# A change to a kernel

A Trainium2 kernel in raw Bass. Each change is traced through the code before it is run; then its result is given, and at the end why.

## The inputs

From the reference program:

~~~python
kernel_name = 'mk_prb_d1_jaxref_r8_91c94c'
~~~

The reference program's inputs, by name, type and shape:

~~~text
L0_attn_x: float32 [8, 512, 128]
L0_attn_Wq: float32 [128, 512]
L0_attn_Wk: float32 [128, 512]
L0_attn_Wv: float32 [128, 512]
L0_attn_Wa: float32 [128, 512]
L0_attn_ba: float32 [512]
L0_attn_Wo: float32 [512, 128]
L0_attn_gamma: float32 [128]
L0_attn_beta: float32 [128]
L0_ffn_Wqkv: float32 [6, 128, 3072]
L0_ffn_q_scale: float32 [6, 64]
L0_ffn_k_scale: float32 [6, 64]
L0_ffn_Wo: float32 [6, 1024, 128]
L0_ffn_ln_g: float32 [6, 128]
L0_ffn_ln_b: float32 [6, 128]
L0_ffn_W1: float32 [6, 128, 682]
L0_ffn_b1: float32 [6, 682]
L0_ffn_W2: float32 [6, 341, 128]
L0_ffn_b2: float32 [6, 128]
~~~

## The kernel

This version passes the check below. Parts that the changes do not touch are left out, as marked.

~~~python
import concourse.bass as bass
from concourse import mybir
from contextlib import ExitStack
F32 = mybir.dt.float32
BF16 = mybir.dt.bfloat16
ALU = mybir.AluOpType
ACT = mybir.ActivationFunctionType
AX_X = mybir.AxisListType.X
SEQS, T, D = 8, 512, 128
P = 128
BLKS = T // P
LN_EPS = 1e-5
NORM_MIN2 = 1e-24
RH, RD = 8, 64
RHP = RH // 2
RI = RH * RD
LEVELS = 7
HALF = P // 2
DEPTH, AH, AD, WIN = 6, 16, 64, 32
AI = AH * AD
AHP = AH // 2
GROUPS = 2
GH = AH // GROUPS
# ... lines 24 to 29 stand in the diff
MASKED = -1e30
class Counted:
    def __init__(self, sem, per):
        self.sem, self.per = sem, per
    def upto(self, turn, n):
        return turn * self.per + n
def settle(engine, sem):
    engine.sem_inc(sem, 1)
def wait_for(engine, counted, turn, n):
    if isinstance(turn, int) and counted.upto(turn, n) <= 0:
        return
    engine.wait_ge(counted.sem, counted.upto(turn, n))
class Parts:
    def __init__(self, attention, before, ffn, ffn_end):
        self.attention, self.before, self.ffn, self.ffn_end = attention, before, ffn, ffn_end
        self.next = attention
    def has(self, unit):
        return self.attention if unit >= 0 else self.before
def bcast(ap, axis, n):
    ap = ap.unsqueeze(axis)
    shape = list(ap.shape)
    shape[axis] = n
    return ap.to_broadcast(shape)
def build(nc, a):
    with ExitStack() as ctx:
        def sb(name, shape, dt=F32):
            return ctx.enter_context(nc.sbuf_tensor(name, shape, dt))
        xst = sb("xst", [P, SEQS, T])
        acc = sb("acc", [P, SEQS, T])
# ... lines 59 to 62 left out
def recurrence(nc, a, xst, acc, ident):
    ctx = ExitStack()
    with ctx:
        def sb(name, shape, dt=F32):
            return ctx.enter_context(nc.sbuf_tensor("r_" + name, shape, dt))
        def sig(name, per=1):
            return Counted(ctx.enter_context(nc.semaphore("r_" + name)), per)
# ... lines 70 to 89 left out
        zeros = sb("zeros", [P, T], BF16)
        xnT = pair("xnT", [P, T])
        Q = pair("Q", [P, RHP, T + 4])
        K = pair("K", [P, RHP, T])
        Vc = pair("Vc", [P, BLKS, RI])
        decay = [sb(f"decay{i}", [P, RHP, T >> i]) for i in range(LEVELS + 1)]
# ... lines 96 to 103 left out
        S = sb("S", [P, RHP, BLKS + 1, RD])
        oT = sb("oT", [P, RHP, T + 4])
        pb = [ctx.enter_context(nc.psum_tensor(f"r_p{i}", [P, T], F32)) for i in range(6)]
        po, pv, pm = pb[0:4], pb[4], pb[5]
        pscores = ctx.enter_context(nc.psum_tensor("r_pscores", [P, 2, T], F32))
# ... lines 109 to 125 left out
        k_out = sig("k_out", BLKS)
        vproj = sig("vproj", BLKS)
        v_out = sig("v_out", BLKS)
# ... lines 129 to 147 left out
        settled = sig("settled", 0)
# ... lines 149 to 174 left out
        def _(sp):
# ... lines 176 to 178 left out
            assert LOADED == 16 * len(loads)
# ... lines 180 to 185 left out
        def _(dve):
# ... lines 187 to 201 left out
            NORM_STEPS = 3 * BLKS + 2
            def moments(b, src, mv_, which):
                for i in range(BLKS):
                    chained(nc.vector.bn_stats(stats[:, i, :], src[:, i, :]), front_steps, b, which * NORM_STEPS + 2 * i + 1)
                    settle(dve, settled.sem)
                    chained(nc.vector.bn_aggr(mv_[:, i, :], stats[:, i, :]), front_steps, b, which * NORM_STEPS + 2 * i + 2)
                nc.vector.tensor_scalar(var[:, which, :], mv_[:, :, 1], LN_EPS, None, ALU.add).then_inc(var_ready.sem, 1)
            def normalise(b, src, mv_, out, which):
                dve.wait_ge(r0_ready.sem, r0_ready.upto(b, which + 1))
                at = which * NORM_STEPS + 2 * BLKS
                refine(b, at, BLKS, var[:, which, :], rstd[:, 0:BLKS])
                for i in range(BLKS):
                    step = nc.vector.tensor_scalar(out[:, i, :], src[:, i, :], mv_[:, i, 0:1], rstd[:, i:i + 1],
                                                   ALU.subtract, ALU.mult)
                    if i < BLKS - 1:
                        chained(step, front_steps, b, at + 3 + i + 1)
# ... lines 218 to 248 left out
            def level(b, parity, k):
                lv, hp = divmod(k, RHP)
                h = 1 << lv
                if k == 0:
                    dve.wait_ge(proj_out.sem, proj_out.upto(b, 2 * RHP))
                    dve.wait_ge(k_out.sem, k_out.upto(b, BLKS))
# ... lines 255 to 264 left out
                q_right, k_left = halves(Q[parity][:, hp, 0:T], h, 1), halves(K[parity][:, hp, :], h, 0)
# ... lines 266 to 293 left out
        def _(act):
# ... lines 295 to 300 left out
            def front(b, parity, k):
# ... lines 302 to 307 left out
                if k in TURN_AT:
                    which = TURN_AT[k]
                    act.wait_ge(turned.sem, turned.upto(b, which + 1))
                    if which == 0:
                        nc.scalar.copy(xst[:, one, :], pm[:].unsqueeze(1)).then_inc(turned_out.sem, 1)
# ... lines 313 to 315 left out
                    else:
                        nc.scalar.copy(acc[:, one, :], pm[:].unsqueeze(1)).then_inc(turned_out.sem, 1)
# ... lines 318 to 323 left out
                if k in KTURN_AT:
                    i = KTURN_AT[k]
                    act.wait_ge(kturned.sem, kturned.upto(b, i + 1))
                    nc.scalar.copy(K[parity][:, :, i * P:(i + 1) * P],
                                   pm[:].rearrange("p (h t) -> p h t", t=P)).then_inc(k_out.sem, 1)
                if k in Q_AT:
                    hp = Q_AT[k]
                    act.wait_ge(proj.sem, proj.upto(b, hp + 1))
                    nc.scalar.copy(Q[parity][:, hp, 1:T + 1], pm[:]).then_inc(proj_out.sem, 1)
                if k in LAST_AT:
                    i = LAST_AT[k]
                    act.wait_ge(vproj.sem, vproj.upto(b, i + 1))
                    nc.scalar.copy(Vc[parity][:, i, :], pv[:]).then_inc(v_out.sem, 1)
                    act.wait_ge(proj.sem, proj.upto(b, RHP + i + 1))
                    nc.scalar.activation(decay[0][:, i, :], pm[:], ACT.Sigmoid, bias=ba[:, i:i + 1]).then_inc(proj_out.sem, 1)
            def keep_left_values(b, lv, cp):
# ... lines 340 to 342 left out
                nc.scalar.copy(Vl[:, lv % 2, cp, :], pv[:]).then_inc(vl_out.sem, 1)
            def pack(b, parity, k):
# ... lines 345 to 349 left out
                nc.scalar.copy(Kl[:, k % 2, :].rearrange("p (m r) -> p m r", r=h),
                               halves(K[parity][:, hp, :], h, 0)).then_inc(packed.sem, 1)
            def level(b, parity, k):
                lv, hp = divmod(k, RHP)
                if k == 0:
                    act.wait_ge(k_out.sem, k_out.upto(b, BLKS))
# ... lines 356 to 363 left out
            def end(b, parity, more):
                for hp in range(RHP):
                    act.wait_ge(kd_turned.sem, kd_turned.upto(b, hp + 1))
                    wait_for(act, ds_ready, b, hp - 1)
                    nc.scalar.copy(Kd[:, hp % 2, :, :].rearrange("p c k -> p (c k)"),
                                   (pv if hp % 2 == 0 else pm)[:]).then_inc(kd_out.sem, 1)
                for hp in range(RHP):
                    act.wait_ge(o_ready.sem, o_ready.upto(b, hp + 1))
                    nc.scalar.copy(oT[:, hp, 0:T], po[hp][:]).then_inc(o_out.sem, 1)
                nc.scalar.copy(oT[:, :, T:T + 1], pm[:, 0:RHP].unsqueeze(2)).then_inc(o_out.sem, 1)
            sequences(act, front, level, end)
        @block.gpsimd
        def _(pool):
            def nothing(b, parity, k):
                pass
            def level(b, parity, k):
# ... lines 380 to 385 left out
                settle(pool, settled.sem)
# ... lines 387 to 390 left out
        def _(pe):
            pe.wait_ge(loaded.sem, LOADED)
            pe.wait_ge(set_up.sem, 1)
            mm = nc.tensor.matmul
            def front(b, parity, k):
                x = xnT[parity]
                if k in TURN_AT:
# ... lines 398 to 401 left out
                    for i in range(BLKS):
                        last = nc.tensor.transpose(pm[:, i * P:(i + 1) * P], (xh, xh2, xsum)[which][:, i, :], ident[:])
                    last.then_inc(turned.sem, 1)
                if k in KPROJ_AT:
                    i = KPROJ_AT[k]
                    if i:
                        pe.wait_ge(k_out.sem, k_out.upto(b, i))
                    else:
                        pe.wait_ge(turned_out.sem, turned_out.upto(b, 3))
                    mm(pm[:], x[:, i * P:(i + 1) * P], wk[:], start=True, stop=True).then_inc(kproj.sem, 1)
                if k in KTURN_AT:
                    i = KTURN_AT[k]
                    pe.wait_ge(knormed.sem, knormed.upto(b, i + 1))
                    for hp in range(RHP):
                        last = nc.tensor.transpose(pm[:, hp * P:(hp + 1) * P], ktok[:, hp * P:(hp + 1) * P], ident[:])
                    last.then_inc(kturned.sem, 1)
                if k in Q_AT:
# ... lines 419 to 421 left out
                    else:
                        pe.wait_ge(k_out.sem, k_out.upto(b, BLKS))
                    mm(pm[:], wq[:, hp * P:(hp + 1) * P], x[:], start=True, stop=True).then_inc(proj.sem, 1)
                if k in LAST_AT:
                    i = LAST_AT[k]
                    if i:
                        pe.wait_ge(v_out.sem, v_out.upto(b, i))
                    else:
                        wait_for(pe, vl_out, b, 0)
                    mm(pv[:], x[:, i * P:(i + 1) * P], wv[:], start=True, stop=True).then_inc(vproj.sem, 1)
                    pe.wait_ge(proj_out.sem, proj_out.upto(b, RHP + i))
                    mm(pm[:], wa[:, i * P:(i + 1) * P], x[:], start=True, stop=True).then_inc(proj.sem, 1)
            def left_values(b, lv, cp):
# ... lines 435 to 437 left out
                mm(pv[:], xleft[:, lv % 2, cp, :], wv[:], start=True, stop=True).then_inc(vl_proj.sem, 1)
            def gather(b, k):
                lv, hp = divmod(k, RHP)
                h = 1 << lv
                if lv == 0:
# ... lines 443 to 445 left out
                    mm(po[hp][:], zeros[:, 0:P], zeros[:], start=True, stop=False, skip_group_check=True)
                pe.wait_ge(masked.sem, masked.upto(b, 2 * (k + 1)))
                pe.wait_ge(vl_out.sem, vl_out.upto(b, 2 * (lv + 1)))
                settle(pe, settled.sem)
                for cp in range(2):
                    for e in range(2):
                        out = halves(po[hp][RD * e:RD * e + RD, 2 * P * cp:2 * P * (cp + 1)], h, 1)
                        head = 2 * hp + e
                        last = mm(out, Vl[:, lv % 2, cp, head * RD:(head + 1) * RD],
                                  PM[:, k % 2, e, cp, :].rearrange("p (m r) -> p m r", r=h),
                                  start=False, stop=False, skip_group_check=True)
                last.then_inc(summed.sem, 1)
            def level(b, parity, k):
                lv, hp = divmod(k, RHP)
                h = 1 << lv
                if k == 0:
                    pe.wait_ge(v_out.sem, v_out.upto(b, BLKS))
# ... lines 463 to 470 left out
                for e in range(2):
                    wait_for(pe, masked, b, 2 * (k - 1) + e + 1)
                    settle(pe, settled.sem)
                    rows = slice(RD * e, RD * e + RD)
                    for c in range(BLKS):
                        left = Kl[rows, k % 2, HALF * c:HALF * (c + 1)]
                        right = halves(Q[parity][rows, hp, P * c:P * (c + 1)], h, 1)
                        col, at = HALF * (c // 2), HALF * (c % 2)
                        last = mm(pscores[at:at + HALF, e, col:col + HALF], left, right, start=True, stop=True,
                                  skip_group_check=True)
                    last.then_inc(scored.sem, 1)
# ... lines 482 to 485 left out
            def turn_keys(b, parity, hp):
                bank = pv if hp % 2 == 0 else pm
                if hp >= 2:
                    pe.wait_ge(kd_out.sem, kd_out.upto(b, hp - 1))
                for c in range(BLKS):
                    last = nc.tensor.transpose(bank[:, P * c:P * (c + 1)], K[parity][:, hp, P * c:P * (c + 1)], ident[:])
                last.then_inc(kd_turned.sem, 1)
            def end(b, parity, more):
# ... lines 494 to 496 left out
                pe.wait_ge(v_out.sem, v_out.upto(b + 1 if more else b, BLKS))
# ... lines 498 to 500 left out
                for hp in range(RHP):
                    pe.wait_ge(kd_out.sem, kd_out.upto(b, hp + 1))
                    pe.wait_ge(v_out.sem, v_out.upto(b, BLKS))
                    if hp >= 2:
                        pe.wait_ge(state_ready.sem, state_ready.upto(b, hp - 1))
                    settle(pe, settled.sem)
                    for c in range(BLKS):
                        for e in range(2):
                            head = 2 * hp + e
                            last = mm(psc[hp % 2][RD * e:RD * e + RD, RD * c:RD * (c + 1)],
# ... lines 511 to 513 left out
                    last.then_inc(ds_ready.sem, 1)
# ... lines 515 to 517 left out
                for hp in range(RHP):
                    pe.wait_ge(state_ready.sem, state_ready.upto(b, hp + 1))
                    settle(pe, settled.sem)
                    for e in range(2):
                        rows = slice(RD * e, RD * e + RD)
                        for c in range(1, BLKS):
                            mm(po[hp][rows, P * c:P * (c + 1)], S[rows, hp, c, :], Q[parity][rows, hp, P * c:P * (c + 1)],
                               start=False, stop=(c == BLKS - 1), skip_group_check=True)
                        last = mm(pm[rows, hp:hp + 1], S[rows, hp, BLKS, :], Q[parity][rows, hp, T:T + 1],
                                  start=True, stop=True, skip_group_check=True)
                    last.then_inc(o_ready.sem, 1)
                pe.wait_ge(o_out.sem, o_out.upto(b, RHP + 1))
                for hp in range(RHP):
                    last = mm(po[3][:], wo[:, hp, :], oT[:, hp, 1:T + 1], start=(hp == 0), stop=(hp == RHP - 1))
                last.then_inc(y_ready.sem, 1)
            sequences(pe, front, level, end)
def layers(nc, a, xst, ident):
    ctx = ExitStack()
    with ctx:
        def sb(name, shape, dt=F32):
            return ctx.enter_context(nc.sbuf_tensor("l_" + name, shape, dt))
        def sig(name, per=1):
            return Counted(ctx.enter_context(nc.semaphore("l_" + name)), per)
        wqkv = sb("wqkv", [P, 3 * AI])
        wo = sb("wo", [P, AHP, D])
        w1 = sb("w1", [P, 2 * FF])
        w2 = sb("w2", [P, 3, D])
        vecs = sb("vecs", [P, 9])
        b1, b2, ln_g, ln_b = vecs[:, 0:6], vecs[:, 6:7], vecs[:, 7:8], vecs[:, 8:9]
        qk_rows = sb("qk_rows", [P, DEPTH, 2, AD])
        cos_base = sb("cos_base", [P, 2, BLKS, AD])
        sin_base = sb("sin_base", [P, 2, BLKS, AD])
        cos_t = sb("cos_t", [P, 2, BLKS, AD])
        sin_t = sb("sin_t", [P, 2, BLKS, AD])
        mask_f = sb("mask_f", [P, 2, GH * 2 * WIN])
        mask = sb("mask", [P, 2, GH * 2 * WIN], BF16)
        ident_b = sb("ident_b", [P, P], BF16)
        xs = sb("xs", [P, WIN + T])
        sq = sb("sq", [P, 2, GH * AD])
        ssq, n2, lnv, r0, rr, nt = (sb(n, [P, 2 * GH]) for n in ("ssq", "n2", "lnv", "r0", "rr", "nt"))
        qn = sb("qn", [P, 2, GH * AD])
# ... lines 559 to 565 stand in the diff
        pr = sb("pr", [P, 2, GH * 2 * WIN])
        prT = sb("prT", [P, GHP, P])
        on = sb("on", [P, GH * AD])
        oT = sb("oT", [P, AHP, T])
        x1 = sb("x1", [P, T])
        xs1 = sb("xs1", [P, T])
        stats = sb("stats", [P, BLKS, 6])
        mv = sb("mv", [P, BLKS, 2])
        fn2, flnv, fr0, frr, fnt = (sb(n, [P, BLKS]) for n in ("fn2", "flnv", "fr0", "frr", "fnt"))
        xh = sb("xh", [P, BLKS, P])
        xnT = sb("xnT", [P, T])
        gpre = sb("gpre", [P, 3, T])
        gl = sb("gl", [P, 3, T])
        hid = sb("hid", [P, 3, T])
        pqk = ctx.enter_context(nc.psum_tensor("l_pqk", [P, 2, T], F32))
        pta, ptb, ps, po, pv, pf = (ctx.enter_context(nc.psum_tensor(f"l_p{i}", [P, T], F32)) for i in range(6))
        c_ready = sig("c_ready", 0)
        w_ready = sig("w_ready", 0)
        consts = sig("consts", 0)
        settled = sig("settled", 0)
        att_ok = sig("att_ok")
        ffn_ok = sig("ffn_ok")
        tables = sig("tables", 6)
        tables_ok = sig("tables_ok")
        x_out = sig("x_out")
        xs_ready = sig("xs_ready", 2)
        qk_proj = sig("qk_proj", UNITS)
        squared = sig("squared", UNITS)
        ssq_ready = sig("ssq_ready", UNITS)
        n2_ready = sig("n2_ready", UNITS)
        ln_ready = sig("ln_ready", UNITS)
        r0_ready = sig("r0_ready", UNITS)
        refined = sig("refined", 3 * UNITS)
        qn_ready = sig("qn_ready", UNITS)
        cosed = sig("cosed", UNITS)
        rotated = sig("rotated", 4 * UNITS)
# ... lines 602 to 609 stand in the diff
        exped = sig("exped", UNITS)
        sums = sig("sums", 2 * UNITS)
        p_turned = sig("p_turned", UNITS)
        p_out = sig("p_out", UNITS)
        weighed = sig("weighed", 2 * UNITS)
        o_normed = sig("o_normed", UNITS)
        o_turned = sig("o_turned", UNITS)
        o_out = sig("o_out", UNITS)
        y_ready = sig("y_ready")
        x1_ready = sig("x1_ready")
        xs1_ready = sig("xs1_ready", 2)
        x1_turned = sig("x1_turned")
        ln_steps = sig("ln_steps", 2 * BLKS + 3 + BLKS - 1)
        fn2_ready, fln_ready, fr0_ready = sig("fn2_ready"), sig("fln_ready"), sig("fr0_ready")
        xh_ready = sig("xh_ready")
        xh_turned = sig("xh_turned")
        xn_ready = sig("xn_ready")
        up = sig("up", 6)
        g_out = sig("g_out", 3)
        gelued = sig("gelued", 2)
        hid_ready = sig("hid_ready", 3)
        down = sig("down")
# ... lines 632 to 643 left out
        def _(sp):
# ... lines 645 to 653 left out
            def attention_weights(row):
                cols = 3 * AI // 3
                return [(wqkv[:, i * cols:(i + 1) * cols].unsqueeze(1),
                         a["L0_ffn_Wqkv"][row, :, i * cols:(i + 1) * cols].rearrange("l p n -> p l n")) for i in range(3)]
# ... lines 658 to 668 left out
                sp.wait_ge(x_out.sem, (l + 1) * SEQS)
                load(l, ffn_weights)
                sp.wait_ge(w_ready.sem, (l + 1) * (A_DMA + F_DMA))
                sp.sem_inc(ffn_ok.sem, SEQS)
            layer(0)
            if DEPTH > 1:
                with sp.Fori(1, DEPTH) as l:
                    sp.wait_ge(v_proj.sem, l * SEQS * v_proj.per)
                    layer(l)
        @block.gpsimd
        def _(pool):
            pool.wait_ge(c_ready.sem, 80)
            def make_tables(l):
                row = bass.ds(l, 1)
                for j in range(2):
                    nc.gpsimd.tensor_tensor(cos_t[:, j, :, :], cos_base[:, j, :, :],
                                            qk_rows[:, row, j, :].to_broadcast([P, BLKS, AD]),
                                            ALU.mult).then_inc(tables.sem, 1)
                    for lo, hi in ((slice(0, 32), slice(32, 64)), (slice(32, 64), slice(0, 32))):
                        nc.gpsimd.tensor_tensor(sin_t[:, j, :, lo], sin_base[:, j, :, lo],
                                                qk_rows[:, row, j, hi].to_broadcast([P, BLKS, 32]),
                                                ALU.mult).then_inc(tables.sem, 1)
                pool.wait_ge(tables.sem, tables.upto(l, 6))
                pool.sem_inc(tables_ok.sem, SEQS)
            def rotate(it):
                for u in range(UNITS):
                    m = u // GROUPS
                    pool.wait_ge(qn_ready.sem, qn_ready.upto(it, u + 1))
                    wait_for(pool, roped, it, u)
                    for j in range(2):
                        src = qn[:, j, :].rearrange("p (h d) -> p h d", d=AD)
                        dst = t2[:, j, :].rearrange("p (h d) -> p h d", d=AD)
                        for lo, hi in ((slice(0, 32), slice(32, 64)), (slice(32, 64), slice(0, 32))):
                            nc.gpsimd.tensor_tensor(dst[:, :, lo], src[:, :, hi], bcast(sin_t[:, j, m, lo], 1, GH),
                                                    ALU.mult).then_inc(rotated.sem, 1)
            make_tables(0)
            rotate(0)
            if SEQS > 1:
                with pool.Fori(1, SEQS) as it:
                    rotate(it)
            if DEPTH > 1:
                with pool.Fori(1, DEPTH) as l:
                    pool.wait_ge(roped.sem, l * SEQS * roped.per)
                    make_tables(l)
                    settle(pool, settled.sem)
                    with pool.Fori(0, SEQS) as b:
                        rotate(l * SEQS + b)
        @block.vector
        def _(dve):
            def chained(instruction, signal, turn, n):
                instruction.then_inc(signal.sem, 1)
                wait_for(dve, signal, turn, n)
            def refine(tmp, x, guess, out, signal, turn, n):
                chained(nc.vector.tensor_tensor(tmp, guess, guess, ALU.mult), signal, turn, n + 1)
                chained(nc.vector.scalar_tensor_tensor(tmp, x, -0.5, tmp, ALU.mult, ALU.mult), signal, turn, n + 2)
# ... lines 724 to 730 stand in the diff
            dve.wait_ge(consts.sem, 1)
            dve.sem_inc(x_out.sem, SEQS)
            nc.vector.tensor_copy(xs[0:64, WIN:].unsqueeze(1), xst[0:64, 0:1, :]).then_inc(xs_ready.sem, 1)
            def body(it, parts):
                def next_stream():
                    dve.wait_ge(v_proj.sem, v_proj.upto(it, v_proj.per))
                    dve.wait_ge(x_out.sem, it + 2)
                    nc.vector.tensor_copy(xs[0:64, WIN:].unsqueeze(1), xst[0:64, slot(it + 1), :]).then_inc(xs_ready.sem, 1)
                def softmax_begin(u):
                    dve.wait_ge(scored.sem, scored.upto(it, 2 * u + 2))
                    scores = ps[:].rearrange("p (h k) -> p h k", k=2 * WIN)
                    chained(nc.vector.reduce_max(mx[:], scores, axis=AX_X), max_ready, it, u + 1)
                    wait_for(dve, exped, it, u)
                    nc.vector.tensor_tensor(sim[:].rearrange("p (h k) -> p h k", k=2 * WIN), scores,
                                            bcast(mx[:], 2, 2 * WIN), ALU.subtract).then_inc(sim_ready.sem, 1)
                def softmax_sum(u):
                    dve.wait_ge(exped.sem, exped.upto(it, u + 1))
                    chained(nc.vector.reduce_sum(rs[:, u % 2, :], pr[:, u % 2, :].rearrange("p (h k) -> p h k", k=2 * WIN),
                                                 axis=AX_X), sums, it, 2 * u + 1)
                    chained(nc.vector.reciprocal(rinv[:, u % 2, :], rs[:, u % 2, :]), sums, it, 2 * u + 2)
                def norms(u):
# ... lines 752 to 782 left out
                def moments(j):
                    dve.wait_ge(x1_turned.sem, x1_turned.upto(j, 1))
                    for i in range(BLKS):
                        chained(nc.vector.bn_stats(stats[:, i, :], pf[:, i * P:(i + 1) * P]), ln_steps, j, 2 * i + 1)
                        settle(dve, settled.sem)
# ... lines 788 to 810 left out
                for s in range(UNITS):
                    if parts.has(s - 3):
                        normalise_out(s - 3)
                    if parts.has(s - 2):
                        softmax_sum(s - 2)
                    if parts.has(s):
# ... lines 817 to 821 left out
                    if parts.has(s):
# ... lines 823 to 825 left out
                    if s == UNITS - 1 and parts.next:
                        next_stream()
                    if parts.has(s - 1):
                        softmax_begin(s - 1)
                    if parts.has(s):
                        rope_end(s)
                    if s == 0 and parts.ffn_end:
                        hidden(it - 2, 1)
                    if s == 1 and parts.ffn_end:
                        stream_out(it - 2)
                    if s == 3 and parts.ffn:
                        residual(it - 1)
                    if s == 4 and parts.ffn:
                        moments(it - 1)
            turns(dve, body)
        @block.scalar
        def _(act):
            act.wait_ge(consts.sem, 1)
            nc.scalar.copy(xs[64:128, WIN + 1:].unsqueeze(1), xst[64:128, 0:1, 0:T - 1]).then_inc(xs_ready.sem, 1)
            def body(it, parts):
                nc.scalar.preload_act_table_set("natural_log_exp_and_others")
                def keep_square(u):
                    act.wait_ge(qk_proj.sem, qk_proj.upto(it, u + 1))
                    nc.scalar.activation(sq[:], pqk[:], ACT.Square).then_inc(squared.sem, 1)
                def keep_q(u):
                    act.wait_ge(q_turned.sem, q_turned.upto(it, u + 1))
                    nc.scalar.copy(qT[:].rearrange("p h t -> p (h t)"), pta[:]).then_inc(q_out.sem, 1)
# ... lines 853 to 868 stand in the diff
                def keep_o(u):
                    m, g = divmod(u % UNITS, GROUPS)
                    act.wait_ge(o_turned.sem, o_turned.upto(it, u + 1))
                    nc.scalar.copy(oT[:, g * GHP:(g + 1) * GHP, m * P:(m + 1) * P],
                                   ptb[:].rearrange("p (h t) -> p h t", t=P)).then_inc(o_out.sem, 1)
                def exponentials(u):
                    act.wait_ge(sim_ready.sem, sim_ready.upto(it, u + 1))
                    wait_for(act, p_turned, it, u - 1)
                    wait_for(act, sums, it, 2 * (u - 1))
                    nc.scalar.activation(pr[:, u % 2, :], sim[:], ACT.Exp, scale=QK_SCALE).then_inc(exped.sem, 1)
                def next_stream():
                    act.wait_ge(v_proj.sem, v_proj.upto(it, v_proj.per))
                    act.wait_ge(x_out.sem, it + 2)
                    nc.scalar.copy(xs[64:128, WIN + 1:].unsqueeze(1), xst[64:128, slot(it + 1), 0:T - 1]).then_inc(xs_ready.sem, 1)
                def shift(j):
                    act.wait_ge(x1_ready.sem, x1_ready.upto(j, 1))
                    nc.scalar.copy(xs1[0:64, :], x1[0:64, :]).then_inc(xs1_ready.sem, 1)
                    nc.scalar.copy(xs1[64:128, 1:T], x1[64:128, 0:T - 1]).then_inc(xs1_ready.sem, 1)
                def guess_std(j):
                    act.wait_ge(fn2_ready.sem, fn2_ready.upto(j, 1))
                    nc.scalar.activation(flnv[:], fn2[:], ACT.Ln).then_inc(fln_ready.sem, 1)
                    act.wait_ge(fln_ready.sem, fln_ready.upto(j, 1))
                    nc.scalar.activation(fr0[:], flnv[:], ACT.Exp, scale=-0.5).then_inc(fr0_ready.sem, 1)
                def keep_normed(j):
                    act.wait_ge(xh_turned.sem, xh_turned.upto(j, 1))
                    nc.scalar.activation(xnT[:], pf[:], ACT.Identity, bias=ln_b[:, 0:1], scale=ln_g[:, 0:1]).then_inc(xn_ready.sem, 1)
                def keep_gate(j, i):
                    n = FT[i][1]
                    act.wait_ge(up.sem, up.upto(j, i + 1))
                    nc.scalar.activation(gpre[0:n, i, :], pf[0:n, :], ACT.Identity, bias=b1[0:n, 3 + i:4 + i]).then_inc(g_out.sem, 1)
                def gelu(j):
                    n = FT[2][1]
                    act.wait_ge(g_out.sem, g_out.upto(j, 3))
                    nc.scalar.activation(gl[:, 0:2, :], gpre[:, 0:2, :], ACT.Gelu).then_inc(gelued.sem, 1)
                    nc.scalar.activation(gl[0:n, 2, :], gpre[0:n, 2, :], ACT.Gelu).then_inc(gelued.sem, 1)
                for s in range(UNITS):
                    if parts.has(s):
                        keep_square(s)
                    if parts.has(s - 1):
                        keep_q(s - 1)
# ... lines 909 to 923 stand in the diff
                        next_stream()
                    if parts.has(s - 1):
                        exponentials(s - 1)
                    if s == 3 and parts.ffn:
                        shift(it - 1)
                    if s == 4 and parts.ffn:
                        guess_std(it - 1)
                    if s == 5 and parts.ffn:
                        keep_normed(it - 1)
                    if s == 6 and parts.ffn:
                        keep_gate(it - 1, 1)
                    if s == 7 and parts.ffn:
                        gelu(it - 1)
            turns(act, body)
        @block.tensor
        def _(pe):
            mm = nc.tensor.matmul
            pe.wait_ge(consts.sem, 1)
            def body(it, parts):
                def project(u):
                    m, g = divmod(u, GROUPS)
                    if u == 0:
# ... lines 946 to 948 left out
                    for j in range(2):
                        at = j * AI + g * GH * AD
                        last = mm(pqk[:, j, :], xs[:, WIN + m * P:WIN + (m + 1) * P], wqkv[:, at:at + GH * AD],
                                  start=True, stop=True)
                    last.then_inc(qk_proj.sem, 1)
                def turn(bank, src, done):
                    for i in range(GHP):
                        last = nc.tensor.transpose(bank[:, i * P:(i + 1) * P], src[:, i * P:(i + 1) * P], ident[:])
                    last.then_inc(done.sem, 1)
                def turn_q(u):
                    pe.wait_ge(roped.sem, roped.upto(it, u + 1))
                    wait_for(pe, p_out, it, u - 1)
                    turn(pta, t1[:, 0, :], q_turned)
                def turn_k(u):
                    wait_for(pe, o_out, it, u - 2)
                    turn(ptb, t1[:, 1, :], k_turned)
                def turn_p(u):
                    pe.wait_ge(exped.sem, exped.upto(it, u + 1))
                    if parts.has(u + 1):
                        pe.wait_ge(q_out.sem, q_out.upto(it, u + 2))
                    else:
                        wait_for(pe, p_out, it, u)
                    turn(pta, pr[:, u % 2, :], p_turned)
                def turn_o(u):
                    pe.wait_ge(o_normed.sem, o_normed.upto(it, u + 1))
                    if parts.has(u + 2):
                        pe.wait_ge(k_out.sem, k_out.upto(it, u + 3))
# ... lines 976 to 987 stand in the diff
                    m, g = divmod(u % UNITS, GROUPS)
                    if e == 0:
                        pe.wait_ge(q_out.sem, q_out.upto(it, u + 1))
                        pe.wait_ge(k_out.sem, k_out.upto(it, u + 1))
                        wait_for(pe, sim_ready, it, u)
                        mm(ps[:], ident_b[:], mask[:, 0 if m == 0 else 1, :], start=True, stop=False, skip_group_check=True)
                    else:
                        pe.wait_ge(scored.sem, scored.upto(it, 2 * u + 1))
                        settle(pe, settled.sem)
# ... lines 997 to 1006 stand in the diff
                    m, g = divmod(u % UNITS, GROUPS)
                    if e == 0:
# ... lines 1009 to 1014 stand in the diff
                    rows = slice(64 * e, 64 * e + 64)
                    for h in range(e, GH, 2):
                        hp = g * GHP + h // 2
                        for w in range(WPB):
                            last = mm(po[WIN * w:WIN * (w + 1), AD * h:AD * (h + 1)],
                                      prT[rows, h // 2, WIN * w:WIN * (w + 1)],
                                      V[rows, m % 2, w, AD * hp:AD * (hp + 1)],
                                      start=True, stop=True, skip_group_check=True)
                    last.then_inc(weighed.sem, 1)
                def project_out(j):
                    pe.wait_ge(ffn_ok.sem, ffn_ok.upto(j, 1))
                    pe.wait_ge(o_out.sem, o_out.upto(j, UNITS))
                    pe.wait_ge(x_out.sem, SEQS + j)
                    for i in range(AHP):
                        last = mm(pf[:], wo[:, i, :], oT[:, i, :], start=(i == 0), stop=(i == AHP - 1))
                    last.then_inc(y_ready.sem, 1)
                def turn_x1(j):
                    pe.wait_ge(xs1_ready.sem, xs1_ready.upto(j, 2))
                    turn(pf, xs1[:], x1_turned)
                def turn_xh(j):
                    pe.wait_ge(xh_ready.sem, xh_ready.upto(j, 1))
                    turn(pf, xh[:].rearrange("p b t -> p (b t)"), xh_turned)
                def gate_up(j, i):
                    if i == 0:
                        pe.wait_ge(xn_ready.sem, xn_ready.upto(j, 1))
                    else:
                        pe.wait_ge(g_out.sem, g_out.upto(j, i))
                    at, n = FT[i]
                    mm(pf[0:n, :], w1[:, FF + at:FF + at + n], xnT[:], start=True, stop=True).then_inc(up.sem, 1)
                def value_up(j, i):
                    if i == 0:
                        pe.wait_ge(g_out.sem, g_out.upto(j, 3))
                    else:
                        pe.wait_ge(hid_ready.sem, hid_ready.upto(j, i))
                    at, n = FT[i]
                    mm(pf[0:n, :], w1[:, at:at + n], xnT[:], start=True, stop=True).then_inc(up.sem, 1)
                def project_down(j):
                    pe.wait_ge(hid_ready.sem, hid_ready.upto(j, 3))
                    for i, (_, n) in enumerate(FT):
                        last = mm(pf[:], w2[0:n, i, :], hid[0:n, i, :], start=(i == 0), stop=(i == 2))
                    last.then_inc(down.sem, 1)
                for s in range(UNITS):
                    if parts.has(s):
                        project(s)
                    if parts.has(s - 1):
# ... lines 1060 to 1066 stand in the diff
                        value_up(it - 2, 2)
                    if s == 3 and parts.ffn:
                        project_out(it - 1)
                    if s == 4 and parts.ffn:
                        turn_x1(it - 1)
                    if s == 6 and parts.ffn:
                        gate_up(it - 1, 0)
                    if s == 7 and parts.ffn:
                        gate_up(it - 1, 2)
                    if parts.has(s - 1):
# ... lines 1077 to 1084 stand in the diff
                        turn_o(s - 3)
                    if parts.has(s - 2):
                        weigh(s - 2, 0)
                    if s == 0 and parts.ffn_end:
                        value_up(it - 2, 1)
                    if s == 1 and parts.ffn_end:
                        project_down(it - 2)
                    if s == 5 and parts.ffn:
                        turn_xh(it - 1)
                    if s == 6 and parts.ffn:
                        gate_up(it - 1, 1)
                    if parts.has(s - 2):
                        weigh(s - 2, 1)
            turns(pe, body)
def combine(nc, a, xst, acc, ident):
    ctx = ExitStack()
    with ctx:
        res = ctx.enter_context(nc.sbuf_tensor("c_res", [P, 2, T], F32))
        tok = ctx.enter_context(nc.sbuf_tensor("c_tok", [P, 2, T], F32))
        banks = [ctx.enter_context(nc.psum_tensor(f"c_p{i}", [P, T], F32)) for i in range(2)]
        added, turned, copied, stored = (ctx.enter_context(nc.semaphore("c_" + n)) for n in ("added", "turned", "copied", "stored"))
        out_d = a["out"].rearrange("s (b p) d -> s p b d", p=P)
# ... lines 1107 to 1114 left out
        def _(pe):
            for b in range(SEQS):
# ... lines 1117 to 1119 left out
                for i in range(BLKS):
                    last = nc.tensor.transpose(banks[b % 2][:, i * P:(i + 1) * P], res[:, b % 2, i * P:(i + 1) * P], ident[:])
                last.then_inc(turned, 1)
        @block.scalar
        def _(act):
            for b in range(SEQS):
# ... lines 1126 to 1128 left out
                nc.scalar.copy(tok[:, b % 2, :], banks[b % 2][:]).then_inc(copied, 1)
# ... lines 1130 to 1139 left out
def vectors(inputs):
    import numpy as np
    ba = np.asarray(inputs["L0_attn_ba"]).reshape(RHP, P)
    r = np.stack([*ba, np.asarray(inputs["L0_attn_gamma"]), np.asarray(inputs["L0_attn_beta"])], 1)
    b1 = np.asarray(inputs["L0_ffn_b1"])
    out = np.zeros((DEPTH, P, 9), b1.dtype)
    for part in range(2):
        for j, (at, n) in enumerate(FT):
            out[:, 0:n, 3 * part + j] = b1[:, part * FF + at:part * FF + at + n]
    for j, name in enumerate(("L0_ffn_b2", "L0_ffn_ln_g", "L0_ffn_ln_b")):
        out[:, :, 6 + j] = np.asarray(inputs[name])
    return {"r_vectors": np.ascontiguousarray(r), "l_vectors": out}
def shape_constants():
    import numpy as np
    f = np.float32
    half = np.arange(0, AD, 2, dtype=f)
    inv_freq = (f(1.0) / np.power(f(10000.0), half / f(AD))).astype(f)
    t = np.arange(T, dtype=f)
    freqs = (t[:, None] * inv_freq[None, :]).astype(f)
    freqs = np.concatenate([freqs, freqs], -1)
    base = ((half + f(0.4 * AD)) / f(1.4 * AD)).astype(f)
    power = ((t - T // 2) / f(WIN // 2)).astype(f)
    scale = np.power(base[None, :], power[:, None]).astype(f)
    scale = np.concatenate([scale, scale], -1)
    sign = np.where(np.arange(AD) < AD // 2, f(-1), f(1))
    cos, sin = np.cos(freqs), np.sin(freqs) * sign
# ... lines 1166 to 1174 stand in the diff
    window_mask = np.stack([np.tile(m0, (1, GH)), np.tile(m, (1, GH))], 1).astype(f)
    p, j = np.arange(P) % HALF, np.arange(HALF)
    same = np.stack([(p[:, None] >> lv) == (j[None, :] >> lv) for lv in range(LEVELS)], 1)
    own = (np.arange(P)[:, None] // HALF) == np.arange(2)[None, :]
    level = (own[:, None, :, None] & same[:, :, None, :]).reshape(P, LEVELS, P).astype(f)
    return {"ident": np.eye(P, dtype=f), "level_masks": level, "rope_cos": both(cos), "rope_sin": both(sin),
            "window_mask": window_mask}
def kernel(**inputs):
    import numpy as np
    import concourse.bacc as bacc
    from concourse.bass_utils import run_bass_kernel_spmd
    nc = bacc.Bacc("TRN2", target_bir_lowering=False, num_devices=1)
    arrays, aps = {}, {}
    for name in _INS:
        arrays[name + "_dram"] = np.ascontiguousarray(inputs[name])
    for name, table in {**vectors(inputs), **shape_constants()}.items():
        arrays[name + "_dram"] = table
    for key, x in arrays.items():
        aps[key[:-5]] = nc.dram_tensor(key, x.shape, mybir.dt.from_np(x.dtype), kind="ExternalInput").ap()
    aps["out"] = nc.dram_tensor("out_dram", (SEQS, T, D), F32, kind="ExternalOutput").ap()
    build(nc, aps)
    r = run_bass_kernel_spmd(nc, [arrays], core_ids=[0])
    return r.results[0]["out_dram"]
~~~

## The check

Each version is built for the chip and then run in the instruction-level simulator with its race detector on. The run must end, and the outputs must be finite and agree with the reference within bounds. A version can fail by a data race, a semaphore race, a deadlock, NaN or inf, wrong values, a read of memory that it has not written, or a refusal by the build. The simulator fills memory that was never written with NaN and refuses most reads of bytes that still belong to an earlier tile.

## Change 1, to the kernel above

~~~diff
--- before.py
+++ after.py
@@ -24,6 +24,7 @@
 GHP = GH // 2
 UNITS = BLKS * GROUPS
 WPB = P // WIN
+PAIRS = T // (2 * WIN)
 QK_SCALE = 8.0
 FF = int(D * 4 * 2 / 3)
 FT = [(0, 128), (128, 128), (256, FF - 256)]
@@ -559,7 +560,7 @@
         t1 = sb("t1", [P, 2, GH * AD])
         t2 = sb("t2", [P, 2, GH * AD])
         qT = sb("qT", [P, GHP, P])
-        kT = sb("kT", [P, AHP, WIN + T])
+        kT = sb("kT", [P, AHP, 2, PAIRS + 1, WIN])
         V = sb("V", [P, 2, WPB, AHP * AD])
         mx, rs, rinv = sb("mx", [P, GH]), sb("rs", [P, 2, GH]), sb("rinv", [P, 2, GH])
         sim = sb("sim", [P, GH * 2 * WIN])
@@ -602,8 +603,9 @@
         roped = sig("roped", UNITS)
         q_turned, k_turned = sig("q_turned", UNITS), sig("k_turned", UNITS)
         q_out, k_out = sig("q_out", UNITS), sig("k_out", UNITS)
-        v_proj = sig("v_proj", WPB * BLKS)
-        v_out = sig("v_out", WPB * BLKS)
+        v_proj = sig("v_proj", PAIRS)
+        v_out = sig("v_out", 2 * PAIRS)
+        v_mixed = sig("v_mixed", 2 * (PAIRS - 1))
         scored = sig("scored", 2 * UNITS)
         max_ready = sig("max_ready", UNITS)
         sim_ready = sig("sim_ready", UNITS)
@@ -724,7 +726,7 @@
                 chained(nc.vector.scalar_tensor_tensor(out, tmp, 1.5, guess, ALU.add, ALU.mult), signal, turn, n + 3)
             nc.vector.memset(xs[:], 0.0)
             nc.vector.memset(xs1[:], 0.0)
-            nc.vector.memset(kT[:, :, 0:WIN], 0.0)
+            nc.vector.memset(kT[:, :, 1, 0, :], 0.0)
             dve.wait_ge(c_ready.sem, 80)
             nc.vector.tensor_copy(mask[:], mask_f[:])
             nc.vector.tensor_copy(ident_b[:], ident[:]).then_inc(consts.sem, 1)
@@ -853,16 +855,24 @@
                 def keep_k(u):
                     m, g = divmod(u % UNITS, GROUPS)
                     act.wait_ge(k_turned.sem, k_turned.upto(it, u + 1))
-                    nc.scalar.copy(kT[:, g * GHP:(g + 1) * GHP, WIN + m * P:WIN + (m + 1) * P],
-                                   ptb[:].rearrange("p (h t) -> p h t", t=P)).then_inc(k_out.sem, 1)
+                    places = slice(2 * m + 1, 2 * m + 3)
+                    nc.scalar.copy(kT[:, g * GHP:(g + 1) * GHP, :, places, :],
+                                   ptb[:].rearrange("p (h k w t) -> p h w k t", w=2, t=WIN, k=2)).then_inc(k_out.sem, 1)
                 def guess_norm(u):
                     act.wait_ge(n2_ready.sem, n2_ready.upto(it, u + 1))
                     nc.scalar.activation(lnv[:], n2[:], ACT.Ln).then_inc(ln_ready.sem, 1)
                     act.wait_ge(ln_ready.sem, ln_ready.upto(it, u + 1))
                     nc.scalar.activation(r0[:], lnv[:], ACT.Exp, scale=-0.5).then_inc(r0_ready.sem, 1)
-                def keep_values(w):
-                    act.wait_ge(v_proj.sem, v_proj.upto(it, w + 1))
-                    nc.scalar.copy(V[:, (w // WPB) % 2, w % WPB, :], pv[:]).then_inc(v_out.sem, 1)
+                def keep_values(k):
+                    act.wait_ge(v_proj.sem, v_proj.upto(it, k + 1))
+                    for w in (2 * k, 2 * k + 1):
+                        nc.scalar.copy(V[:, (w // WPB) % 2, w % WPB, :], pv[:]).then_inc(v_out.sem, 1)
+                def mix_values(k):
+                    at, before = 2 * k, 2 * k - 1
+                    act.wait_ge(v_out.sem, v_out.upto(it, at + 1))
+                    for rows in (slice(WIN, 2 * WIN), slice(3 * WIN, 4 * WIN)):
+                        nc.scalar.copy(V[rows, (at // WPB) % 2, at % WPB, :],
+                                       V[rows, (before // WPB) % 2, before % WPB, :]).then_inc(v_mixed.sem, 1)
                 def keep_p(u):
                     act.wait_ge(p_turned.sem, p_turned.upto(it, u + 1))
                     nc.scalar.copy(prT[:].rearrange("p h t -> p (h t)"), pta[:]).then_inc(p_out.sem, 1)
@@ -909,15 +919,15 @@
                         keep_k(s - 1)
                     if parts.has(s):
                         guess_norm(s)
-                        keep_values(2 * s)
+                        keep_values(s)
                     if s == 6 and parts.ffn:
                         keep_gate(it - 1, 0)
                     if s == 7 and parts.ffn:
                         keep_gate(it - 1, 2)
                     if parts.has(s - 2):
                         keep_p(s - 2)
-                    if parts.has(s):
-                        keep_values(2 * s + 1)
+                    if parts.has(s) and s:
+                        mix_values(s)
                     if parts.has(s - 3):
                         keep_o(s - 3)
                     if s == UNITS - 1 and parts.next:
@@ -976,12 +986,12 @@
                     else:
                         wait_for(pe, o_out, it, u)
                     turn(ptb, on[:], o_turned)
-                def values(w):
-                    wait_for(pe, v_out, it, w)
+                def values(k):
+                    wait_for(pe, v_out, it, 2 * k)
                     settle(pe, settled.sem)
                     for e in range(2):
                         cols = wqkv[:, 2 * AI:3 * AI].rearrange("p (h e d) -> p e h d", e=2, d=AD)[:, e, :, :]
-                        last = mm(pv[64 * e:64 * e + 64, :], xs[:, WIN * w:WIN * w + 64], cols, start=True, stop=True,
+                        last = mm(pv[64 * e:64 * e + 64, :], xs[:, WIN + 64 * k:WIN + 64 * (k + 1)], cols, start=True, stop=True,
                                   skip_group_check=True)
                     last.then_inc(v_proj.sem, 1)
                 def score(u, e):
@@ -997,10 +1007,12 @@
                     rows = slice(64 * e, 64 * e + 64)
                     for h in range(e, GH, 2):
                         for w in range(WPB):
-                            at = (m * WPB + w) * WIN
+                            k = (m * WPB + w) // 2
+                            keys = kT[rows, g * GHP + h // 2, :, :, :].rearrange("p s k t -> p (s k) t")
+                            places = slice(k + 1, k + 1 + PAIRS + 1, PAIRS) if w % 2 == 0 else slice(k + 1, k + 1 + PAIRS + 2, PAIRS + 1)
                             last = mm(ps[WIN * w:WIN * (w + 1), 2 * WIN * h:2 * WIN * (h + 1)],
                                       qT[rows, h // 2, WIN * w:WIN * (w + 1)],
-                                      kT[rows, g * GHP + h // 2, at:at + 2 * WIN],
+                                      keys[:, places, :],
                                       start=False, stop=(h >= GH - 2), skip_group_check=True)
                     last.then_inc(scored.sem, 1)
                 def weigh(u, e):
@@ -1009,6 +1021,7 @@
                         pe.wait_ge(p_out.sem, p_out.upto(it, u + 1))
                         wait_for(pe, o_normed, it, u)
                         pe.wait_ge(v_out.sem, v_out.upto(it, WPB * (u // GROUPS + 1)))
+                        pe.wait_ge(v_mixed.sem, v_mixed.upto(it if u >= 0 else it - 1, WPB * (m + 1) - 2))
                     else:
                         pe.wait_ge(weighed.sem, weighed.upto(it, 2 * u + 1))
                     settle(pe, settled.sem)
@@ -1060,7 +1073,7 @@
                         turn_q(s - 1)
                         turn_k(s - 1)
                     if parts.has(s):
-                        values(2 * s)
+                        values(s)
                     if s == 0 and parts.ffn_end:
                         value_up(it - 2, 0)
                     if s == 1 and parts.ffn_end:
@@ -1077,8 +1090,6 @@
                         score(s - 1, 0)
                     if parts.has(s - 2):
                         turn_p(s - 2)
-                    if parts.has(s):
-                        values(2 * s + 1)
                     if parts.has(s - 1):
                         score(s - 1, 1)
                     if parts.has(s - 3):
@@ -1166,9 +1177,10 @@
     both = lambda x: np.ascontiguousarray(
         np.stack([x * scale, x / scale]).reshape(2, BLKS, P, AD).transpose(2, 0, 1, 3).astype(f))
     i = np.arange(P) % WIN
+    even = (np.arange(P) // WIN) % 2 == 0
     key = np.arange(2 * WIN)
-    prev = key[None, :] < WIN
-    ok = np.where(prev, key[None, :] >= i[:, None], key[None, :] - WIN <= i[:, None])
+    prev = (key[None, :] < WIN) != even[:, None]
+    ok = np.where(prev, key[None, :] % WIN >= i[:, None], key[None, :] % WIN <= i[:, None])
     first_window = (np.arange(P) < WIN)[:, None] & prev
     m = np.where(ok, f(0), f(MASKED))
     m0 = np.where(first_window, f(MASKED), m)
~~~

### Trace

1. Hunks in order.
 - `PAIRS = T // (2 * WIN)` = 8.
 - `kT` changes from [P, 8, 544] to [P, 8, 2, 9, 32].
 - `v_proj` has 8 per turn, `v_out` 16, and the new `v_mixed` 14.
 - The memset moves to `kT[:, :, 1, 0, :]`.
 - `keep_k` writes through a permuted view.
 - `keep_values(k)` copies bank `pv` into two V windows, and `mix_values` copies rows inside V.
 - The ACT loop calls change.
 - `values(k)` projects 64 tokens from column `WIN + 64 * k`.
 - `score` takes a strided key pair.
 - `weigh` gains a `v_mixed` wait.
 - The PE loop drops `values(2 * s + 1)`.
 - The window mask is rebuilt.

2. Key layout. In `keep_k`, unit u with block m has 128 tokens, split as k=2, w=2, t=32. Window 4m+2k+w goes to `kT[.., w, 2m+1+k, :]`, so window 2j lands at parity 0, place j+1, and window 2j+1 at parity 1, place j+1. For m=0 the places are 1 and 2; for m=3 they are 7 and 8, the last of nine. Element counts agree: 4·2·2·32 = 512 on both sides.

3. Is that copy legal? The destination's last two dims merge (place stride 32, t stride 1). The PSUM source has h step 128, w step 32, k step 64, t step 1, which is four free dims that do not merge. The Trainium skill's SBUF page describes an operand as a start address plus step/count pairs in a 4-D layout, with partitions carried separately as an active channel count. Four free pairs fit that description. The skill does not say whether ACTIVATE carries a shorter pattern; it names a three-pattern 3-D layout only for a VectorE form. A small risk of refusal stays.

4. Key reads in `score`. The flattened view has 18 places.
 - Even window, k=0: `slice(1, 10, 8)` gives 1 and 9, which are window 0 and parity 1 place 0. The latter is zeroed by `nc.vector.memset(kT[:, :, 1, 0, :], 0.0)` before `consts`, on which PE waits.
 - Even, k=3: 4 and 12, windows 6 and 5.
 - Even, k=7: 8 and 16, end 17, windows 14 and 13.
 - Odd, k=0: `slice(1, 11, 9)` gives 1 and 10, windows 0 and 1.
 - Odd, k=7: 8 and 17, end 18, windows 14 and 15.

 All stay in bounds. Parity 0 place 0 is never written, but the smallest index read is 1. Each moving operand is 2×32 = 64 columns, the output's width.

5. Does the mask follow that order? Even windows hold current then previous; odd ones previous then current. For an even row, `(key < WIN) != True` marks keys 32–63 as previous; for an odd row, keys 0–31. The limits use `key % WIN`, as the old rule did. For rows 0–31, `first_window` blocks the previous half, columns 32–63, exactly where the zero keys stand. The mask matches.

6. Values. `values(k)` reads columns 32+64k to 96+64k; for k=7 this ends at 544, the width of `xs`. Bank rows 0–31 of each 64-row half are window 2k, rows 32–63 window 2k+1. Copied to V window 2k+1, this is previous then current. V window 2k needs its second half replaced by window 2k−1. `mix_values` takes rows 32–63 and 96–127 from window 2k−1, whose second half is window 2k−1's own tokens. Mixing odd windows never occurs, so the source is intact. Window 0 keeps window 1's finite values there, but its probabilities come from −1e30 and are zero.

7. Is the mix ordered after the copies? Its wait is `v_out` ≥ 16·it + 2k+1. For k=1 that is 3: windows 0, 1 and 2 are done, so the source (1) and target (2) have landed. For k=2, 5 covers windows 3 and 4, which lie in different V slots. For k=7, 15 covers 13 and 14. All these increments come from ScalarE, a strict FIFO queue, attached to the copies, so the count names definite instructions. This wait closes both the read-after-write and the overwrite.

8. `weigh`'s counts. Mixes before block m ends: k=1 to 2m+1, two increments each, 4m+2 = `WPB * (m + 1) - 2`. m=0 gives 2; m=1 gives 6; m=3 gives 14, the period. For u=−2 and −1, m=3 and the turn is `it - 1`, giving 14·it, everything from the previous turn. `v_out` for those units is 16·it. No off-by-one appears.

9. Can `v_mixed` hang? `weigh(s-2, 0)` with s=2 has m=0 and needs mix 1, issued by ACT in step 1. With s=8 (next turn's step 0), m=3 needs mix 7 from step 7. ACT reaches mix(s) after `keep_values(s)`, which needs `values(s)`; PE issues that before step s's weigh. `values(s)` needs `v_out` 2s, from ACT's step s−1. `keep_p(s-2)` precedes the mix and needs `turn_p`, also earlier on PE than weigh. The chain advances without a cycle.

10. V slot reuse. At s=4, `keep_values(4)` overwrites windows 0 and 1 of slot 0, read by units 0 and 1. `weigh(1, 1)` is issued in step 3, before `values(4)`; the TensorE page states that matmuls complete in program order, so `v_proj` reaching 5 covers it. At the next turn's step 2, slot 1's last reader is u=−1 in step 1, before `values(2)`. The mix follows its own `keep_values`, so it inherits this order.

11. `pv` reuse and removed waits. `values(k)` waits `v_out` ≥ 2k, both copies of the preceding pair; for k=0 this is the whole previous turn. The removed `values(2 * s + 1)` took its `v_out` wait and settle with it, and ACT's removed keep took a `v_proj` wait. `score(s-1, 1)` has its own `scored` wait; `keep_o` waits `o_turned`; `exponentials` waits `sim_ready`, `p_turned` and `sums`. None leaned on the lost waits.

12. Stream and weight reload. `next_stream` waits for `v_proj.per` = 8, reached by `values(7)`, after `project(7)` on PE; every read of `xs` is then complete. SP's weight wait uses the same `.per` across eight sequences, so `wqkv` is free too.

13. Space and key reuse. `kT` grows by 1024 bytes; the visible layer tensors plus `xst` and `acc` come to about 176 KiB, well below 208 KiB. New `keep_k` writes follow `k_turned`, whose transpose PE issues after older scores of the same places.

14. Weighing: layout, mask and counts agree. The riskiest new access for order is the in-place V mix, closed by `act.wait_ge(v_out.sem, v_out.upto(it, at + 1))` and the `v_mixed` wait in `weigh`. The remaining doubt is the four-free-dim source in `keep_k`, which fits the stated 4-D layout. The version is expected to pass, with a build refusal as the leading alternative.

Verdict before the run: it passes the check (chance of passing: 77 in 100).

### Result

The version passed the check.

## Why change 1 passed

A near version failed with a data race:

~~~text
RaceCondition: Serialization hazard (Pool instruction with Q7 core 2 reading SBUF partitions 32-47 then Pool instruction with Q7 core 0 reading SBUF partitions 32-47): the earlier instruction is Pool instruction #75 and engine Pool is only synchronized with Pool instructions through #71 when the current instruction issues; two Q7 cores both reading, or both writing, the same 16 SBUF partitions at the same time can corrupt data and hang the Pool engine (seen on trn2 hardware). Make the Pool engine wait for the earlier instruction's completion before it issues the current one.
Earlier instruction:
[cut]
~~~

From that version to this one:

~~~diff
--- before.py
+++ after.py
@@ -693,13 +693,5 @@
                 pool.wait_ge(tables.sem, tables.upto(l, 6))
                 pool.sem_inc(tables_ok.sem, SEQS)
-            def mix_values(it, k):
-                at, before = 2 * k, 2 * k - 1
-                pool.wait_ge(v_out.sem, v_out.upto(it, at + 1))
-                settle(pool, settled.sem)
-                for rows in (slice(WIN, 2 * WIN), slice(3 * WIN, 4 * WIN)):
-                    nc.gpsimd.tensor_copy(V[rows, (at // WPB) % 2, at % WPB, :],
-                                          V[rows, (before // WPB) % 2, before % WPB, :]).then_inc(v_mixed.sem, 1)
             def rotate(it):
-                assert UNITS == PAIRS
                 for u in range(UNITS):
                     m = u // GROUPS
@@ -712,6 +704,4 @@
                             nc.gpsimd.tensor_tensor(dst[:, :, lo], src[:, :, hi], bcast(sin_t[:, j, m, lo], 1, GH),
                                                     ALU.mult).then_inc(rotated.sem, 1)
-                    if u:
-                        mix_values(it, u)
             make_tables(0)
             rotate(0)
@@ -878,4 +868,10 @@
                     for w in (2 * k, 2 * k + 1):
                         nc.scalar.copy(V[:, (w // WPB) % 2, w % WPB, :], pv[:]).then_inc(v_out.sem, 1)
+                def mix_values(k):
+                    at, before = 2 * k, 2 * k - 1
+                    act.wait_ge(v_out.sem, v_out.upto(it, at + 1))
+                    for rows in (slice(WIN, 2 * WIN), slice(3 * WIN, 4 * WIN)):
+                        nc.scalar.copy(V[rows, (at // WPB) % 2, at % WPB, :],
+                                       V[rows, (before // WPB) % 2, before % WPB, :]).then_inc(v_mixed.sem, 1)
                 def keep_p(u):
                     act.wait_ge(p_turned.sem, p_turned.upto(it, u + 1))
@@ -931,4 +927,6 @@
                     if parts.has(s - 2):
                         keep_p(s - 2)
+                    if parts.has(s) and s:
+                        mix_values(s)
                     if parts.has(s - 3):
                         keep_o(s - 3)
~~~

The easiest place to break is the copy inside V: window `2k` must take rows 32–63 and 96–127 of window `2k-1` after both have been filled and before `weigh` reads them. `act.wait_ge(v_out.sem, v_out.upto(it, at + 1))` orders the fills, and `pe.wait_ge(v_mixed.sem, ...)` orders the reader.

The near version made the same copy with `nc.gpsimd.tensor_copy` right after `rotate`'s `tensor_tensor` calls. Its wait was on `v_out`, which ScalarE raises, and `settle` is only `engine.sem_inc(sem, 1)`. Neither waits for Pool's own instructions. In a Pool instruction cores count from the operand's start partition. A full-width `tensor_tensor` gives partitions 32–47 to core 2, while a copy starting at partition 32 gives them to core 0. That matches the message; #75 is likely a `rotate` multiply and the current instruction likely the first mix copy. The message supplies the rule: two cores must not both read the same 16 partitions unless Pool waits between.

Here `nc.scalar.copy` does the mixing, so no Pool copy starts at partition 32. The same `tensor_tensor` lines remain in `rotate`, but there the printed multiplies all run at full width, so each core keeps its own 16 partitions. The Trainium skill describes ScalarE's queue as strict FIFO, with no such split.

The trace in hindsight. The forecast was right. Step 7 decided it, with steps 8 and 10: the `v_out` count covers windows `2k-1` and `2k`, and the `v_mixed` thresholds 2, 6 and 14 recount correctly. The result settles step 3's doubt: the build and simulator accept the `ptb` source with four free dims (steps 128, 32, 64, 1). It does not settle how a chip runs that copy; not run. The trace did not ask what the choice of ScalarE for the mixing avoids, which is what the near run shows. Step 13's space total covered printed tensors only, and said so.

To carry over. When a copy on part of the partitions is placed on Pool beside full-width Pool work, count the Q7 cores from each operand's start partition and look for a wait on Pool's own earlier instruction; a wait on another engine's semaphore that was raised without waiting for that instruction, or a bare `sem_inc`, does not supply it.
